# A change to a kernel

A Trainium2 kernel in raw Bass. Each change is traced through the code before it is run; then its result is given, and at the end why.

## The inputs

From the reference program:

~~~python
kernel_name = 'mk_macaron_d1_jaxref_r4_90f700'
~~~

The reference program's inputs, by name, type and shape:

~~~text
L0_attn_hidden: float32 [4, 1024, 256]
L0_attn_norm1_w: float32 [256]
L0_attn_norm2_w: float32 [256]
L0_attn_g_wq: float32 [256, 256]
L0_attn_g_kv_down: float32 [256, 64]
L0_attn_g_k_up: float32 [64, 64]
L0_attn_g_v_up: float32 [64, 64]
L0_attn_g_wo: float32 [256, 256]
L0_attn_l_wq: float32 [256, 256]
L0_attn_l_wk: float32 [256, 64]
L0_attn_l_wv: float32 [256, 64]
L0_attn_l_wo: float32 [256, 256]
L0_ffn_sim_matrix: float32 [256, 8]
L0_ffn_gates: float32 [8]
L0_ffn_q_proj: float32 [8, 256, 128]
L0_ffn_k_proj: float32 [8, 256, 128]
L0_ffn_v_proj: float32 [8, 256, 128]
L0_ffn_o_proj: float32 [8, 128, 256]
~~~

## The kernel

This version passes the check below. Parts that the changes do not touch are left out, as marked.

~~~python
import concourse.bass as bass
from concourse import mybir
from contextlib import ExitStack
P = 128
B, S, C = 4, 1024, 256
TILES = S // P
CT = C // P
HALF = 512
E, D = 8, 128
H, KVH, HD = 16, 4, 16
LAT = 64
WIN = 64
QK = (H + KVH) * HD
QKV = QK + KVH * HD
GW = LAT + H * HD
LW = QKV
AW = GW + LW + 2 * C
SPAN = P + WIN
XM = 4
PR = 6
LAG = 2
MASKED = -30000.0
K_ID, K_NEG, K_WIN, K_TRI8, K_COS = 0, 128, 256, 256 + SPAN, 256 + SPAN + 64
K_TRI = K_COS + 4 * 64
K_ALL = K_TRI + 128
F32, F16, F32R, I32 = mybir.dt.float32, mybir.dt.float16, mybir.dt.float32r, mybir.dt.int32
ALU, ACT, AX = mybir.AluOpType, mybir.ActivationFunctionType, mybir.AxisListType
class Mem:
    def __init__(self, nc, ctx):
        def sb(name, shape, dt=F32):
            return ctx.enter_context(nc.sbuf_tensor(name, shape, dt))
        self.const = sb("const", [P, K_ALL])
        self.ident16 = sb("ident16", [P, P], F16)
        self.zeros16 = sb("zeros16", [P, P], F16)
        self.win16 = sb("win16", [P, 2, SPAN], F16)
        self.tri16 = sb("tri16", [P, P], F16)
# ... lines 37 to 39 left out
        self.o_lo = sb("o_lo", [P, E * C], F32R)
        self.a_hi = sb("a_hi", [P, CT, AW], F32R)
        self.a_lo = sb("a_lo", [P, CT, AW], F32R)
        self.kv_up = sb("kv_up", [LAT, 2 * KVH * HD])
        self.sn_hi = sb("sn_hi", [P, CT, E], F32R)
        self.sn_lo = sb("sn_lo", [P, CT, E], F32R)
        self.sig = sb("sig", [P, E])
        self.norm_w = sb("norm_w", [P, 2, CT])
        self.xa = sb("xa", [P, TILES, C])
# ... lines 49 to 61 stand in the diff
        assert (word + words) * 4 <= self.arena_bytes, (name, word + words)
        self.views += 1
        return self.nc.alloc_sbuf_tensor_at(f"{name}_{self.views}", [P, n], dt, offset=self.base + 4 * word, align_bytes=4)[:]
    def carve(self, *parts):
        word, views = 0, {}
        for name, n, dt in parts:
            views[name] = self.at(name, word, n, dt)
            word += n // 2 if dt == F16 else n
        return views
class Chain:
    def __init__(self, eng, sem):
        self.eng, self.sem, self.n = eng, sem, 0
    def done(self, ins):
        self.n += 1
        ins.then_inc(self.sem, 1)
    def wait(self):
        self.eng.wait_ge(self.sem, self.n)
    def link(self, ins):
        self.done(ins)
        self.wait()
def semaphores(nc, ctx, stage, names):
    return {name: ctx.enter_context(nc.semaphore(f"{stage}_{name}")) for name in names.split()}
def rsqrt(nc, chain, out, t, x):
    chain.link(nc.vector.tensor_scalar(t.bitcast(I32), x.bitcast(I32), 1, None, ALU.logical_shift_right))
    chain.link(nc.vector.tensor_scalar(out.bitcast(I32), t.bitcast(I32), -1.0, float(0x5F3759DF), ALU.mult, ALU.add))
    for _ in range(3):
        chain.link(nc.vector.scalar_tensor_tensor(t, out, -0.5, out, ALU.mult, ALU.mult))
        chain.link(nc.vector.tensor_tensor(t, t, x, ALU.mult))
        last = nc.vector.scalar_tensor_tensor(out, t, 1.5, out, ALU.add, ALU.mult)
        chain.link(last)
SETUP_SEMS = "const w oo aw misc cast stage hi chain pchain pre sq exp"
def setup(nc, m, q, ins):
# ... lines 94 to 101 left out
    with nc.Block() as block:
        @block.sync
        def _(sp):
            sp.dma_start(m.const[:], ins["const"]).then_inc(q["const"], 16)
            sp.dma_start(sim, ins["L0_ffn_sim_matrix"].rearrange("(t p) e -> p t e", p=P)).then_inc(q["misc"], 16)
# ... lines 107 to 110 left out
            sp.dma_start(gt, ins["L0_ffn_gates"].partition_broadcast(P)).then_inc(q["misc"], 16)
            for i, n in enumerate(("q", "k", "v")):
                sp.dma_start(wst[:, i], ins[f"L0_ffn_{n}_proj"].rearrange("e (t p) d -> p (e t) d", p=P)).then_inc(q["w"], 16)
            sp.dma_start(v["ost"].rearrange("p (e c) -> p e c", e=E),
                         ins["L0_ffn_o_proj"].rearrange("e d c -> d e c")).then_inc(q["oo"], 16)
# ... lines 116 to 128 left out
        def _(act):
# ... lines 130 to 137 left out
            nc.scalar.activation(gt, gt, ACT.Exp, scale=-1.0).then_inc(q["exp"], 1)
            act.wait_ge(q["w"], 48)
            nc.scalar.copy(m.w_hi[:], wst).then_inc(q["hi"], 1)
            act.wait_ge(q["oo"], 16)
            nc.scalar.copy(m.o_hi[:], v["ost"]).then_inc(q["hi"], 1)
            act.wait_ge(q["cast"], 4)
            nc.scalar.copy(m.a_hi[:], ast).then_inc(q["hi"], 1)
        @block.vector
        def _(dve):
            chain = Chain(dve, q["chain"])
            dve.wait_ge(q["misc"], 64)
            nc.vector.tensor_tensor(sq, sim, sim, ALU.mult).then_inc(q["sq"], 1)
            dve.wait_ge(q["const"], 16)
# ... lines 151 to 161 left out
            for t in range(CT):
                for i, (a, n) in enumerate(((0, GW), (GW, LW))):
                    nc.vector.tensor_scalar(ast[:, t, a:a + n], ast[:, t, a:a + n], m.norm_w[:, i, t:t + 1], None,
                                            ALU.mult).then_inc(q["cast"], 1)
# ... lines 166 to 168 left out
            dve.wait_ge(q["hi"], 1)
            nc.vector.tensor_tensor(m.w_lo[:], wst, m.w_hi[:].bitcast(F32), ALU.subtract)
            dve.wait_ge(q["hi"], 2)
            nc.vector.tensor_tensor(m.o_lo[:], v["ost"], m.o_hi[:].bitcast(F32), ALU.subtract)
            dve.wait_ge(q["hi"], 3)
# ... lines 174 to 181 left out
def layernorm(nc, m, dve, chain, x, out, ready, done):
    var, rstd, t_ = (m.small[:, i, :] for i in (0, 1, 4))
    for h in range(2):
        ready(h)
        r = slice(4 * h, 4 * h + 4)
        for t in range(4 * h, 4 * h + 4):
            chain.done(nc.vector.bn_stats(m.stats[:, t, :], x[:, t, :]))
        chain.wait()
        for t in range(4 * h, 4 * h + 4):
            chain.done(nc.vector.bn_aggr(m.mv[:, t, :], m.stats[:, t, :]))
        chain.wait()
        chain.link(nc.vector.tensor_scalar(var[:, r], m.mv[:, r, 1], 1e-5, None, ALU.add))
        rsqrt(nc, chain, rstd[:, r], t_[:, r], var[:, r])
# ... lines 195 to 200 stand in the diff
                                  m.const[:, K_ID:K_ID + P])
    return ins
def three_pass(nc, out, w_hi, w_lo, x_hi, x_lo, first, last):
    nc.tensor.matmul(out, w_hi, x_hi, start=first, stop=False)
    nc.tensor.matmul(out, w_lo, x_hi, start=False, stop=False)
    return nc.tensor.matmul(out, w_hi, x_lo, start=False, stop=last)
def ffn(nc, m, q, b, x_dram, out_dram, first):
    x, out = (m.xa, m.xb) if first else (m.xb, m.xa)
    v = m.carve(("xmh", XM * CT * HALF, F32R), ("xml", XM * CT * HALF, F32R), ("qt", S, F32), ("kt", S, F32),
# ... lines 210 to 222 left out
    qt, kt, vt, at_hi, at_lo, cnt, rsum, nmax, rinv = (v[n] for n in
        ("qt", "kt", "vt", "at_hi", "at_lo", "cnt", "rsum", "nmax", "rinv"))
    ps = m.ps
    var, rstd, ss, rn = (m.small[:, i, :] for i in range(4))
    XB = [0, 1]
    LG = 2
    MB = [2, 3]
    QB = [4, 5, 6]
    VB = [0, 3]
    EARLY = 2
    AB = [7, 4]
# ... lines 234 to 238 left out
    before = [sum(len(chunks(j)) for j in range(i)) for i in range(TILES + 1)]
    def scores_of(i):
        bank = score_bank(i)
        return (ps[:, bank:bank + 2, :] if i >= 4 else ps[:, bank:bank + 1, :]).rearrange("p b n -> p (b n)")
    early = {0: "v0", 1: "s0 s1", 2: "t0 s2", 3: "t1 s3", 4: "t2", 5: "t3 a0", 6: "o0", 7: "o1"}
# ... lines 244 to 248 left out
    with nc.Block() as block:
        @block.sync
        def _(sp):
            if first:
                for h, s in enumerate((q["x0"], q["x1"])):
                    sp.dma_start(x[:, 4 * h:4 * h + 4, :],
                                 x_dram[bass.ds(b, 1), h * HALF:(h + 1) * HALF, :].rearrange("b (t p) c -> p (b t) c", p=P)).then_inc(s, 16)
# ... lines 256 to 377 left out
            def exponentials(i):
                act.wait_ge(q["nm"], i + 1)
                if i >= 2:
                    act.wait_ge(q["ptc"], before[i - 1])
                nc.scalar.activation(pp[:, i % 2, 0:(i + 1) * P], scores_of(i)[:, 0:(i + 1) * P], ACT.Exp, bias=nmax[:, i:i + 1],
                                     accum_out=rsum[:, i:i + 1]).then_inc(q["exp"], 1)
# ... lines 384 to 393 left out
        def _(pe):
# ... lines 395 to 426 left out
            def values(h):
                pe.wait_ge(q["ev"], 3 * h + 3)
                for t in range(4):
                    last = nc.tensor.transpose(ps[:, VB[h], t * P:(t + 1) * P], vt[:, t * P:(t + 1) * P], m.const[:, K_ID:K_ID + P])
                last.then_inc(q["vt"], 1)
            def scores(i):
                pe.wait_ge(q["ev"], 6 if i >= 4 else 3)
                if i == 5:
                    pe.wait_ge(q["atl"], 1)
                if i >= 2:
                    pe.wait_ge(q["exp"], i - 1)
                n = (i + 1) * P
                for a in range(0, n, HALF):
                    z = min(n, a + HALF)
                    last = nc.tensor.matmul(ps[:, score_bank(i) + a // HALF, 0:z - a], qt[:, i * P:(i + 1) * P], kt[:, a:z],
                                            start=True, stop=True)
                last.then_inc(q["s"], 1)
            def turn_probs(j):
# ... lines 445 to 449 left out
                for c, (k0, k1) in enumerate(chunks(j)):
# ... lines 451 to 453 left out
                    for k in range(k0, k1):
                        last = nc.tensor.transpose(ps[:, probs_bank(n), (k - k0) * P:(k - k0 + 1) * P],
                                                   pp[:, j % 2, k * P:(k + 1) * P], m.const[:, K_ID:K_ID + P])
                    last.then_inc(q["ptc"], 1)
            def attend(h):
# ... lines 459 to 461 left out
                keys = 4 * h + 4
                for k in range(keys):
                    q0 = max(0, k - 4 * h) * P
                    last = nc.tensor.matmul(ps[:, AB[h], q0:HALF], vv[:, k, :], pt[h][:, k, q0:HALF], start=k == 0, stop=k == keys - 1)
                last.then_inc(q["pv"], 1)
            def outputs(j):
                pe.wait_ge(q["atl"], j // 4 + 1)
                if j == EARLY:
                    pe.wait_ge(q["v"], 2)
                for ep in range(4):
                    z = 4 * j + ep
                    if z >= 2:
                        pe.wait_ge(q["z"], 2 * (z - 1))
                    r, c = slice(j * P, (j + 1) * P), slice(2 * ep * C, (2 * ep + 2) * C)
                    three_pass(nc, ps[:, out_bank(z), :], at_hi[:, r], at_lo[:, r], m.o_hi[:, c], m.o_lo[:, c], True, True).then_inc(q["zz"], 1)
            work = {"v": values, "s": scores, "t": turn_probs, "a": attend, "o": outputs}
            pe.wait_ge(q["m"], 1)
            mask_rows(0)
            for n in range(2 * E):
                if n + 1 < 2 * E:
                    mask_rows(n + 1)
                project(n)
# ... lines 484 to 841 stand in the diff
        m = Mem(nc, ctx)
        qs = semaphores(nc, ctx, "setup", SETUP_SEMS)
        qf, qa = semaphores(nc, ctx, "ffn", FFN_SEMS), semaphores(nc, ctx, "att", ATT_SEMS)
        x = ins["L0_attn_hidden"]
        setup(nc, m, qs, ins)
        with nc.Fori(0, B) as b:
            ffn(nc, m, qf, b, x, out, True)
            clear(nc, qf)
# ... lines 850 to 874 left out
def kernel(**inputs):
# ... lines 876 to 879 left out
    arrays, ins = {}, {}
    for name in _INS:
        a = np.ascontiguousarray(inputs[name])
        arrays[f"in_{name}"] = a
        ins[name] = nc.dram_tensor(f"in_{name}", a.shape, mybir.dt.from_np(a.dtype), kind="ExternalInput").ap()
    arrays["in_const"] = constants()
    ins["const"] = nc.dram_tensor("in_const", (P, K_ALL), F32, kind="ExternalInput").ap()
# ... lines 887 to 890 left out
~~~

## The check

Each version is built for the chip and then run in the instruction-level simulator with its race detector on. The run must end, and the outputs must be finite and agree with the reference within bounds. A version can fail by a data race, a semaphore race, a deadlock, NaN or inf, wrong values, a read of memory that it has not written, or a refusal by the build. The simulator fills memory that was never written with NaN and refuses most reads of bytes that still belong to an earlier tile. The race detector takes semaphore waits and drains, with what follows from them, as order. Queue order serves between TensorE's matmuls and transposes, except in the row-tile case below; on another engine it does not order a compute instruction's write after an earlier compute instruction's read, whatever the distance. It also counts as data races, when nothing orders them, two engines on one PSUM bank and 32-partition quadrant, reads included; two matmuls from different row tiles of one tiling mode into one bank and quadrant; and two Pool instructions in which different Q7 cores both read or both write the same 16 partitions, the cores being counted from each operand's start partition. A wait on an engine's compute instruction covers its earlier compute instructions. Most reads of SBUF or PSUM bytes last written under another tensor's name are refused, padding included.

## Change 1, to the kernel above

~~~diff
--- before.py
+++ after.py
@@ -49,13 +49,16 @@
         self.xb = sb("xb", [P, TILES, C])
         self.xn = sb("xn", [P, TILES, C])
         self.xt_hi = sb("xt_hi", [P, CT, S], F32R)
+        lo_base = nc.sbuf_base
         self.xt_lo = sb("xt_lo", [P, CT, S], F32R)
         self.stats = sb("stats", [P, TILES, 6])
         self.mv = sb("mv", [P, TILES, 2])
         self.small = sb("small", [P, 8, TILES])
+        self.rc = sb("rc", [P, 16])
         self.arena_bytes = 78 * 1024
         self.nc, self.base, self.views = nc, nc.sbuf_base, 0
         sb("arena", [P, self.arena_bytes // 4])
+        self.at_xt_lo = nc.alloc_sbuf_tensor_at("at_xt_lo", [P, CT, S], F32, offset=lo_base, align_bytes=4)
         self.ps = ctx.enter_context(nc.psum_tensor("ps", [P, 8, HALF], F32))
     def at(self, name, word, n, dt=F32):
         words = n // 2 if dt == F16 else n
@@ -195,6 +198,10 @@
         for t in range(4 * h, 4 * h + 4):
             done(nc.vector.tensor_scalar(out[:, t, :], x[:, t, :], m.mv[:, t, 0:1], rstd[:, t:t + 1],
                                          ALU.subtract, ALU.mult))
+def normed_mean_square(nc, m, chain, out):
+    rstd = m.small[:, 1, :]
+    chain.link(nc.vector.tensor_tensor(out, m.mv[:, :, 1], rstd, ALU.mult))
+    chain.link(nc.vector.tensor_tensor(out, out, rstd, ALU.mult))
 def transpose_rows(nc, m, pe, src, h, ct, bank):
     for t in range(4):
         ins = nc.tensor.transpose(m.ps[:, bank, t * P:t * P + P], src[:, 4 * h + t, ct * P:ct * P + P],
@@ -484,358 +491,383 @@
                 if n >= E:
                     run(work, early[n - E])
             run(work, late)
-ATT_SEMS = ("chain pchain achain u ss xn tr hi lo lat pj qkv sqd rsq rsp qn hlh hl va kz qtr qt kt s e "
+ATT_SEMS = ("chain pchain u ss rs tr hi lo lat latc pj qkv sqd rsq rsp qn hlh hl va qkt qkc s e "
             "at att an tr2 hi2 lo2 o r used")
 def attention(nc, m, q, local):
-    v = m.carve(("qkv", TILES * QKV, F32), ("t", 4 * QK, F32), ("rot", TILES * QK, F32),
-                ("qe", 4 * H * 4 * HD, F16), ("ke", 4 * KVH * 8 * HD, F16), ("qt", TILES * S, F16), ("kz", KVH * 2 * S, F16),
-                ("va", TILES * KVH * 32, F32), ("sums", 4 * (H + KVH), F32), ("guess", 4 * (H + KVH), F32), ("norms", 4 * (H + KVH), F32))
+    HS = H + KVH
+    HP = TILES // 2
+    v = m.carve(("qkv", TILES * QKV, F32), ("rot", TILES * QK, F32), ("t", HP * QK, F32), ("qe", HP * H * 4 * HD, F16),
+                ("ke", HP * KVH * 8 * HD, F16), ("qt", TILES * S, F16), ("kt", KVH * S, F16), ("va", TILES * KVH * 32, F32),
+                ("sums", HP * HS, F32), ("guess", HP * HS, F32), ("norms", HP * HS, F32), ("early", 2 * HP * QK, F32))
     U = m.xa
     qkv = v["qkv"].rearrange("p (t n) -> p t n", t=TILES)
     rot = v["rot"].rearrange("p (t n) -> p t n", t=TILES)
-    qn = v["t"][:, 0:4 * H * HD].rearrange("p (n d) -> p n d", d=HD)
-    kn = v["t"][:, 4 * H * HD:].rearrange("p (n d) -> p n d", d=HD)
+    qn = v["t"][:, 0:HP * H * HD].rearrange("p (n d) -> p n d", d=HD)
+    kn = v["t"][:, HP * H * HD:].rearrange("p (n d) -> p n d", d=HD)
     qe = v["qe"].rearrange("p (n s d) -> p n s d", s=4, d=HD)
     ke = v["ke"].rearrange("p (n z s d) -> p n z s d", z=2, s=4, d=HD)
     qt = v["qt"].rearrange("p (r n) -> p r n", r=H // 2)
-    kz = v["kz"].rearrange("p (g s n) -> p g s n", g=KVH, s=2)
+    kt = v["kt"].rearrange("p (g n) -> p g n", g=KVH)
     va = v["va"].rearrange("p (t g d) -> p t g d", t=TILES, g=KVH)
-    pr = m.at("pr", 0, PR * 2 * HALF).rearrange("p (r j n) -> p r j n", r=PR, j=2)
-    at = m.at("at", TILES * QKV + 4 * QK + TILES * QK, 2 * HALF).rearrange("p (r n) -> p r n", r=2)
-    rc = m.at("rc", PR * 2 * HALF, 16).rearrange("p (t h) -> p t h", t=4)
-    lat_t = m.at("lat", TILES * QKV + 4 * QK, S)[0:LAT, :]
-    var, rstd, ss, rs = (m.small[:, i, :] for i in range(4))
+    place = [("early", 0), ("early", 1), ("qkv", 0), ("qkv", 1), ("qkv", 2), ("rot", 0)]
+    pr = [v[name][:, i * 2 * HALF:(i + 1) * 2 * HALF].rearrange("p (j n) -> p j n", j=2) for name, i in place]
+    rot_t = v["early"][:, 0:HP * QK]
+    qt_word = TILES * QKV + TILES * QK + HP * QK + HP * H * 2 * HD + HP * KVH * 4 * HD
+    squares = [v["early"][:, HP * QK:2 * HP * QK], m.at("sq1", qt_word, HP * QK)]
+    lat_t = m.at("lat", qt_word + HP * QK, S)[0:LAT, :]
+    row_junk = m.at("junk", qt_word, TILES * C).rearrange("p (t c) -> p t c", t=TILES)
+    at = [m.at_xt_lo[:, i, HALF:] for i in range(2)]
+    ms, ss, rs, guess8 = (m.small[:, i, :] for i in (6, 2, 3, 4))
+    rc = m.rc[:].rearrange("p (t h) -> p t h", t=4)
     ps, ps16 = m.ps, m.ps[:].bitcast(F16)
     cos = m.const[:, K_COS + 128 * local:K_COS + 128 * local + 64].rearrange("p (t f) -> p t f", t=TILES)
     sin = m.const[:, K_COS + 128 * local + 64:K_COS + 128 * local + 128].rearrange("p (t f) -> p t f", t=TILES)
-    HS = H + KVH
     def rotary(h):
-        r, shape = slice(4 * h, 4 * h + 4), [P, 4, HS, HD // 2]
+        r, shape = slice(HP * h, HP * h + HP), [P, HP, HS, HD // 2]
         pair = qkv[:, r, 0:QK].rearrange("p t (h f z) -> p t h f z", h=HS, z=2)
         to = rot[:, r, :].rearrange("p t (h f z) -> p t h f z", h=HS, z=2)
         cb, sb_ = (x[:, r, :].unsqueeze(2).to_broadcast(shape) for x in (cos, sin))
         return pair[:, :, :, :, 0], pair[:, :, :, :, 1], to, cb, sb_
     wo = GW + LW + (C if local else 0)
-    XB, JB, LB = [0, 1], [2, 3], [4, 5]
-    TB, KB = [4, 5], [6, 7]
+    XB, JB, LB = [0, 1, 6, 7], [2, 3], [4, 5]
+    QKB = [6, 4, 5, 7, 0, 1] + 6 * [7]
+    PIECES = [("k", 0), ("q", 0), ("q", 1), ("k", 2), ("q", 2), ("q", 3), ("k", 4), ("k", 6), ("q", 4), ("q", 5), ("q", 6), ("q", 7)]
     SB, VB, AB = [0, 2], [4, 5], 6
-    OB = [0, 1]
-    steps = []
-    for g in range(KVH):
-        if local:
-            for k in range(TILES):
-                steps.append((g, 0, k, None, k * P, min(SPAN, S - k * P), True))
-        else:
-            for h in range(2):
-                for k in range(4 * h + 4):
-                    for a in range(2):
-                        q0 = max(k * P, h * HALF)
-                        steps.append((g, h, k, a, q0, (h + 1) * HALF - q0, k >= 4 * h))
-    unit_end = {}
-    for n, (g, h, k, a, q0, w, diag) in enumerate(steps):
-        if local and k == 3:
-            unit_end[2 * g] = n + 1
-        if k == (TILES - 1 if local else 4 * h + 3):
-            unit_end[2 * g + (1 if local else h)] = n + 1
+    OUT = 7
+    steps, unit_end = [], []
     per = 1 if local else 2
+    for h in range(2):
+        for g in range(KVH):
+            for k in range(4 * h + 4):
+                a0, a1 = max(k * P, h * HALF), (h + 1) * HALF
+                if local:
+                    a1 = min(a1, k * P + SPAN)
+                for a in range(per):
+                    if a1 > a0:
+                        steps.append((g, h, k, a, a0, a1 - a0, a0 - k * P))
+            unit_end.append(len(steps))
+    plan, pending = [], []
+    side = [("q", j) for j in range(6, 12)]
+    start = 5 if not local else 6
+    for i, n in enumerate(range(0, len(steps) + LAG * per, per)):
+        if unit_end[3] <= n < unit_end[3] + per:
+            plan += side
+            side = []
+        if n < len(steps):
+            plan.append(("s", n))
+        if n >= LAG * per:
+            done = n - LAG * per + per
+            plan.append(("p", done - per))
+            plan += [("t", u) for u in pending]
+            if pending == [3]:
+                side = [("x", 0), ("x", 1)] + [("o", t) for t in range(4)]
+            pending = [u for u, end in enumerate(unit_end) if end == done]
+            plan += [("u", u) for u in pending]
+        if i >= start and side:
+            plan.append(side.pop(0))
+    plan += [("t", u) for u in pending] + side
+    def follow(work):
+        for kind, i in plan:
+            if kind in work:
+                work[kind](i)
     with nc.Block() as block:
         @block.gpsimd
         def _(pool):
             chain = Chain(pool, q["pchain"])
-            nc.gpsimd.memset(kz[64:128, :, 0, :], 0.0).then_inc(q["kz"], 1)
-            pool.wait_ge(q["kz"], 1)
-            nc.gpsimd.memset(kz[0:64, :, 1, :], 0.0).then_inc(q["kz"], 1)
-            pool.wait_ge(q["kz"], 2)
             chain.link(nc.gpsimd.memset(va, 0.0))
             chain.link(nc.gpsimd.memset(va[:, :, :, HD:HD + 1], 1.0))
             for h in range(2):
-                r = slice(4 * h, 4 * h + 4)
-                pool.wait_ge(q["qkv"], 4 * h + 4)
+                r = slice(HP * h, HP * h + HP)
+                pool.wait_ge(q["qkv"], HP * h + HP)
                 even, odd, to, cb, sb_ = rotary(h)
-                p1, p2 = (m.xn[:, i, :].rearrange("p t c -> p (t c)")[:, 0:2 * QK].rearrange("p (t h f) -> p t h f", t=4, h=HS)
+                p1, p2 = (m.xn[:, i, :].rearrange("p t c -> p (t c)")[:, 0:HP * QK // 2].rearrange("p (t h f) -> p t h f", t=HP, h=HS)
                           for i in (slice(0, 4), slice(4, 8)))
                 if h:
                     pool.wait_ge(q["rsp"], h)
-                elif not local:
-                    pool.wait_ge(q["pj"], TILES)
                 chain.done(nc.gpsimd.tensor_tensor(p1, even, sb_, ALU.mult))
                 chain.link(nc.gpsimd.tensor_tensor(p2, odd, cb, ALU.mult))
                 nc.gpsimd.tensor_tensor(to[:, :, :, :, 1], p1, p2, ALU.add).then_inc(q["rsp"], 1)
                 nc.gpsimd.tensor_copy(va[:, r, :, 0:HD], qkv[:, r, QK:].rearrange("p t (g d) -> p t g d", d=HD)).then_inc(q["va"], 1)
+            pool.wait_ge(q["qn"], 4)
+            pool.wait_ge(q["qkt"], 6)
+            for z in range(2):
+                nc.gpsimd.tensor_copy(ke[:, :, z, 0:2, :], kn.unsqueeze(2).to_broadcast([P, HP * KVH, 2, HD])).then_inc(q["hlh"], 1)
+            nc.gpsimd.tensor_copy(qe[:, :, 0::2, :], qn.unsqueeze(2).to_broadcast([P, HP * H, 2, HD])).then_inc(q["hlh"], 1)
+            if local:
+                for t in range(TILES):
+                    pool.wait_ge(q["r"], t + 1)
+                    nc.gpsimd.tensor_tensor(m.xb[:, t, :], m.xb[:, t, :], U[:, t, :], ALU.add)
         @block.vector
         def _(dve):
             chain = Chain(dve, q["chain"])
-            if not local:
+            if local:
+                dve.wait_ge(q["ss"], TILES)
+                chain.link(nc.vector.tensor_scalar(ms, ss, 1.0 / C, 1e-6, ALU.mult, ALU.add))
+            else:
                 layernorm(nc, m, dve, chain, m.xb, U, lambda h: None, lambda ins: ins.then_inc(q["u"], 1))
-            dve.wait_ge(q["ss"], TILES)
-            chain.link(nc.vector.tensor_scalar(ss, ss, 1.0 / C, 1e-6, ALU.mult, ALU.add))
-            rsqrt(nc, chain, rs, m.small[:, 4, :], ss)
-            for t in range(TILES):
-                nc.vector.tensor_scalar(m.xn[:, t, :], U[:, t, :], rs[:, t:t + 1], None, ALU.mult).then_inc(q["xn"], 1)
+                normed_mean_square(nc, m, chain, ms)
+                chain.link(nc.vector.tensor_scalar(ms, ms, 1e-6, None, ALU.add))
+            rsqrt(nc, chain, rs, guess8, ms)
+            dve.sem_inc(q["rs"], 1)
             for n in range(4):
                 h, ct = divmod(n, 2)
                 r = slice(h * HALF, (h + 1) * HALF)
                 dve.wait_ge(q["hi"], n + 1)
-                nc.vector.tensor_tensor(m.xt_lo[:, ct, r], ps[:, XB[ct], :], m.xt_hi[:, ct, r].bitcast(F32),
+                nc.vector.tensor_tensor(m.xt_lo[:, ct, r], ps[:, XB[n], :], m.xt_hi[:, ct, r].bitcast(F32),
                                         ALU.subtract).then_inc(q["lo"], 1)
             def rope(h):
-                r = slice(4 * h, 4 * h + 4)
                 even, odd, to, cb, sb_ = rotary(h)
-                t1 = v["t"][:, 0:2 * QK].rearrange("p (t h f) -> p t h f", t=4, h=HS)
-                t2 = v["t"][:, 2 * QK:].rearrange("p (t h f) -> p t h f", t=4, h=HS)
-                dve.wait_ge(q["qkv"], 4 * h + 4)
-                if h == 0 and not local:
-                    dve.wait_ge(q["pj"], TILES)
-                if h == 1:
-                    dve.wait_ge(q["hl"], 3)
+                t1, t2 = (rot_t[:, i * HP * QK // 2:(i + 1) * HP * QK // 2].rearrange("p (t h f) -> p t h f", t=HP, h=HS) for i in range(2))
+                dve.wait_ge(q["qkv"], HP * h + HP)
+                if h:
+                    dve.wait_ge(q["rsq"], h)
                 chain.done(nc.vector.tensor_tensor(t1, even, cb, ALU.mult))
                 chain.link(nc.vector.tensor_tensor(t2, odd, sb_, ALU.mult))
                 nc.vector.tensor_tensor(to[:, :, :, :, 0], t1, t2, ALU.subtract).then_inc(q["rsq"], 1)
+            sums, guess, norms = (v[n_] for n_ in ("sums", "guess", "norms"))
+            def head_sums(h):
                 dve.wait_ge(q["sqd"], h + 1)
-                sums, guess, norms = (v[n_] for n_ in ("sums", "guess", "norms"))
-                chain.link(nc.vector.tensor_reduce(sums, v["t"].rearrange("p (n d) -> p n d", d=HD), AX.X, ALU.add))
+                chain.link(nc.vector.tensor_reduce(sums, squares[h].rearrange("p (n d) -> p n d", d=HD), AX.X, ALU.add))
+            def head_norms(h):
                 chain.link(nc.vector.tensor_scalar(sums, sums, 1.0 / HD, 1e-6, ALU.mult, ALU.add))
                 rsqrt(nc, chain, norms, guess, sums)
-                nv = norms.rearrange("p (t h) -> p t h", t=4)
-                for o, h0, hn in ((qn, 0, H), (kn, H, KVH)):
-                    nc.vector.tensor_tensor(o.rearrange("p (t h) d -> p t h d", t=4),
-                                            rot[:, r, h0 * HD:(h0 + hn) * HD].rearrange("p t (h d) -> p t h d", d=HD),
-                                            nv[:, :, h0:h0 + hn].unsqueeze(3).to_broadcast([P, 4, hn, HD]), ALU.mult).then_inc(q["qn"], 1)
+                dve.wait_ge(q["rsq"], h + 1)
+                dve.wait_ge(q["rsp"], h + 1)
+                nv = norms.rearrange("p (t h) -> p t h", t=HP)
+                for o, h0, hn in ((kn, H, KVH), (qn, 0, H)):
+                    nc.vector.tensor_tensor(o.rearrange("p (t h) d -> p t h d", t=HP),
+                                            rot[:, HP * h:HP * h + HP, h0 * HD:(h0 + hn) * HD].rearrange("p t (h d) -> p t h d", d=HD),
+                                            nv[:, :, h0:h0 + hn].unsqueeze(3).to_broadcast([P, HP, hn, HD]), ALU.mult).then_inc(q["qn"], 1)
             def low_parts(h):
-                dve.wait_ge(q["hlh"], 3 * (h + 1))
-                nc.vector.tensor_tensor(qe[:, :, 1::2, :], qn.unsqueeze(2).to_broadcast([P, 4 * H, 2, HD]), qe[:, :, 0::2, :],
+                dve.wait_ge(q["hlh"], 3 * h + 2)
+                for z in range(2):
+                    nc.vector.tensor_tensor(ke[:, :, z, 2:4, :], kn.unsqueeze(2).to_broadcast([P, HP * KVH, 2, HD]),
+                                            ke[:, :, z, 0:2, :], ALU.subtract).then_inc(q["hl"], 1)
+                dve.wait_ge(q["hlh"], 3 * h + 3)
+                nc.vector.tensor_tensor(qe[:, :, 1::2, :], qn.unsqueeze(2).to_broadcast([P, HP * H, 2, HD]), qe[:, :, 0::2, :],
                                         ALU.subtract).then_inc(q["hl"], 1)
-                for z in range(2):
-                    nc.vector.tensor_tensor(ke[:, :, z, 2:4, :], kn.unsqueeze(2).to_broadcast([P, 4 * KVH, 2, HD]),
-                                            ke[:, :, z, 0:2, :], ALU.subtract).then_inc(q["hl"], 1)
-            def take_q(h):
-                for t in range(4 * h, 4 * h + 4):
-                    dve.wait_ge(q["qtr"], t + 1)
-                    nc.vector.tensor_copy(qt[:, :, t * P:(t + 1) * P],
-                                          ps16[:, TB[t % 2], :].rearrange("p (r n) -> p r n", n=P)).then_inc(q["qt"], 1)
+            def take_piece(j):
+                kind, t = PIECES[j]
+                dve.wait_ge(q["qkt"], j + 1)
+                if kind == "q":
+                    ins = nc.vector.tensor_copy(qt[:, :, t * P:(t + 1) * P], ps16[:, QKB[j], :].rearrange("p (r n) -> p r n", n=P))
+                else:
+                    ins = nc.vector.tensor_copy(kt[:, :, t * P:(t + 2) * P].rearrange("p g (t n) -> p t g n", t=2),
+                                                ps16[:, QKB[j], :].rearrange("p (t g n) -> p t g n", t=2, n=P))
+                ins.then_inc(q["qkc"], 1)
             rope(0)
+            head_sums(0)
+            head_norms(0)
+            rope(1)
+            head_sums(1)
             low_parts(0)
-            rope(1)
-            take_q(0)
+            for j in (1, 2, 4, 5):
+                take_piece(j)
+            head_norms(1)
             low_parts(1)
-            take_q(1)
-            def unit_out(n):
-                g, h = divmod(n, 2)
-                dve.wait_ge(q["used"], unit_end[n])
-                nc.vector.tensor_copy(at[:, n % 2], ps[:, VB[n % 2], :]).then_inc(q["at"], 1)
-            def unit_norm(n):
-                g, h = divmod(n, 2)
-                dve.wait_ge(q["att"], n + 1)
+            def unit_out(u):
+                dve.wait_ge(q["used"], unit_end[u])
+                if u >= 2:
+                    dve.wait_ge(q["att"], u - 1)
+                nc.vector.tensor_copy(at[u % 2], ps[:, VB[u % 2], :]).then_inc(q["at"], 1)
+            def unit_norm(u):
+                h, g = divmod(u, KVH)
+                dve.wait_ge(q["att"], u + 1)
                 a = ps[:, AB, :].rearrange("p (t h d) -> p t h d", t=4, h=4)
                 chain.link(nc.vector.reciprocal(rc, a[:, :, :, HD]))
                 nc.vector.tensor_tensor(m.xn[:, 4 * h:4 * h + 4, g * 64:(g + 1) * 64].rearrange("p t (h d) -> p t h d", d=HD),
                                         a[:, :, :, 0:HD], rc.unsqueeze(3).to_broadcast([P, 4, 4, HD]), ALU.mult).then_inc(q["an"], 1)
-            for u in range(2 * KVH):
-                if u >= 1:
-                    unit_norm(u - 1)
-                unit_out(u)
-            unit_norm(2 * KVH - 1)
-            for n in range(4):
-                h, ct = divmod(n, 2)
-                r = slice(h * HALF, (h + 1) * HALF)
+            def take_rows(n):
+                dve.wait_ge(q["tr2"], n + 1)
+                r = slice(0, HALF)
+                nc.vector.tensor_copy(m.xt_hi[:, n, r], ps[:, OUT, :]).then_inc(q["hi2"], 1)
                 dve.wait_ge(q["hi2"], n + 1)
-                nc.vector.tensor_tensor(m.xt_lo[:, ct, r], ps[:, 6 + ct, :], m.xt_hi[:, ct, r].bitcast(F32),
+                nc.vector.tensor_tensor(m.xt_lo[:, n, r], ps[:, OUT, :], m.xt_hi[:, n, r].bitcast(F32), ALU.subtract).then_inc(q["lo2"], 1)
+            def add_output(t):
+                dve.wait_ge(q["o"], t + 1)
+                o = ps[:, OUT, (t % 2) * C:(t % 2 + 1) * C] if t < 4 else ps[:, t % 2, 0:C]
+                nc.vector.tensor_tensor(U[:, t, :], U[:, t, :], o, ALU.add).then_inc(q["r"], 1)
+            follow({"u": unit_out, "t": unit_norm, "q": take_piece, "x": take_rows, "o": add_output})
+            for ct in range(2):
+                dve.wait_ge(q["hi2"], ct + 3)
+                nc.vector.tensor_tensor(m.xt_lo[:, ct, HALF:], ps[:, VB[ct], :], m.xt_hi[:, ct, HALF:].bitcast(F32),
                                         ALU.subtract).then_inc(q["lo2"], 1)
-            for t in range(TILES):
-                dve.wait_ge(q["o"], t + 1)
-                add = nc.vector.tensor_tensor(U[:, t, :], U[:, t, :], ps[:, OB[t % 2], 0:C], ALU.add)
-                add.then_inc(q["r"], 1)
-                if local:
-                    dve.wait_ge(q["r"], t + 1)
-                    nc.vector.tensor_tensor(m.xb[:, t, :], m.xb[:, t, :], U[:, t, :], ALU.add)
+            for t in range(4, TILES):
+                add_output(t)
         @block.scalar
         def _(act):
-            for t in range(TILES):
-                if not local:
-                    act.wait_ge(q["u"], t + 1)
-                if t:
-                    act.wait_ge(q["ss"], t)
-                nc.scalar.activation(v["t"][:, 0:C], U[:, t, :], ACT.Square, accum_out=ss[:, t:t + 1]).then_inc(q["ss"], 1)
-            for n in range(4):
+            def take_row_half(n):
                 h, ct = divmod(n, 2)
                 act.wait_ge(q["tr"], n + 1)
-                nc.scalar.copy(m.xt_hi[:, ct, h * HALF:(h + 1) * HALF], ps[:, XB[ct], :]).then_inc(q["hi"], 1)
-            if not local:
-                for h in range(2):
+                nc.scalar.copy(m.xt_hi[:, ct, h * HALF:(h + 1) * HALF], ps[:, XB[n], :]).then_inc(q["hi"], 1)
+            if local:
+                for t in range(TILES):
+                    nc.scalar.activation(row_junk[:, t, :], U[:, t, :], ACT.Square, accum_out=ss[:, t:t + 1]).then_inc(q["ss"], 1)
+                    if t % 4 == 3:
+                        take_row_half(t // 4)
+                for n in range(2, 4):
+                    take_row_half(n)
+            else:
+                for n in range(4):
+                    take_row_half(n)
+            act.wait_ge(q["rs"], 1)
+            for h in range(2):
+                if not local:
                     act.wait_ge(q["lat"], h + 1)
-                    nc.scalar.copy(lat_t[:, h * HALF:(h + 1) * HALF], ps[0:LAT, LB[h], :]).then_inc(q["achain"], 1)
-            for t in range(TILES):
-                act.wait_ge(q["pj"], t + 1)
-                nc.scalar.copy(qkv[:, t, :], ps[:, JB[t % 2], 0:QKV]).then_inc(q["qkv"], 1)
-            def squares(h):
-                act.wait_ge(q["rsq"], h + 1)
-                act.wait_ge(q["rsp"], h + 1)
-                nc.scalar.activation(v["t"].rearrange("p (t n) -> p t n", t=4), rot[:, 4 * h:4 * h + 4, :], ACT.Square).then_inc(q["sqd"], 1)
-            def high_parts(h):
-                act.wait_ge(q["qn"], 2 * (h + 1))
-                if h:
-                    act.wait_ge(q["qtr"], 4)
-                nc.scalar.copy(qe[:, :, 0::2, :], qn.unsqueeze(2).to_broadcast([P, 4 * H, 2, HD])).then_inc(q["hlh"], 1)
-                for z in range(2):
-                    nc.scalar.copy(ke[:, :, z, 0:2, :], kn.unsqueeze(2).to_broadcast([P, 4 * KVH, 2, HD])).then_inc(q["hlh"], 1)
-            def take_k(h):
-                for t in range(4 * h, 4 * h + 4):
-                    act.wait_ge(q["qtr"], t + 1)
-                    kp = ps16[:, KB[t % 2], 0:HALF].rearrange("p (g n) -> p g n", n=P)
-                    for s in range(2):
-                        half = slice(64 * s, 64 * s + 64)
-                        nc.scalar.copy(kz[half, :, s, t * P:(t + 1) * P], kp[half]).then_inc(q["kt"], 1)
-            squares(0)
-            high_parts(0)
-            squares(1)
-            act.wait_ge(q["kz"], 2)
-            take_k(0)
-            high_parts(1)
-            take_k(1)
-            for n, (g, h, k, a, q0, w, diag) in enumerate(steps):
-                act.wait_ge(q["s"], n + 1)
-                if n >= PR:
-                    act.wait_ge(q["used"], n - PR + 1)
-                if n == 0:
-                    act.wait_ge(q["hl"], 6)
-                    act.wait_ge(q["va"], 2)
-                w_ = 2 * w if local else w
-                nc.scalar.activation(pr[:, n % PR, :, 0:w_], ps[:, SB[n % 2]:SB[n % 2] + 2, 0:w_], ACT.Exp,
-                                     scale=float(HD) ** -0.5).then_inc(q["e"], 1)
-            for n in range(4):
-                h, ct = divmod(n, 2)
-                act.wait_ge(q["tr2"], n + 1)
-                nc.scalar.copy(m.xt_hi[:, ct, h * HALF:(h + 1) * HALF], ps[:, 6 + ct, :]).then_inc(q["hi2"], 1)
+                    nc.scalar.copy(lat_t[:, h * HALF:(h + 1) * HALF], ps[0:LAT, LB[h], :]).then_inc(q["latc"], 1)
+                for t in range(HP * h, HP * h + HP):
+                    act.wait_ge(q["pj"], t + 1)
+                    nc.scalar.activation(qkv[:, t, :], ps[:, JB[t % 2], 0:QKV], ACT.Copy, scale=rs[:, t:t + 1]).then_inc(q["qkv"], 1)
+                act.wait_ge(q["qkv"], HP * h + HP)
+                nc.scalar.activation(squares[h].rearrange("p (t n) -> p t n", t=HP), qkv[:, HP * h:HP * h + HP, 0:QK],
+                                     ACT.Square).then_inc(q["sqd"], 1)
+            act.wait_ge(q["qn"], 1)
+            for z in range(2):
+                nc.scalar.copy(ke[:, :, z, 0:2, :], kn.unsqueeze(2).to_broadcast([P, HP * KVH, 2, HD])).then_inc(q["hlh"], 1)
+            act.wait_ge(q["qn"], 2)
+            nc.scalar.copy(qe[:, :, 0::2, :], qn.unsqueeze(2).to_broadcast([P, HP * H, 2, HD])).then_inc(q["hlh"], 1)
+            for j in (0, 3):
+                t = PIECES[j][1]
+                act.wait_ge(q["qkt"], j + 1)
+                nc.scalar.copy(kt[:, :, t * P:(t + 2) * P].rearrange("p g (t n) -> p t g n", t=2),
+                               ps16[:, QKB[j], :].rearrange("p (t g n) -> p t g n", t=2, n=P)).then_inc(q["qkc"], 1)
+            act.wait_ge(q["va"], 2)
+            def exponentials(n0):
+                for n in range(n0, min(n0 + per, len(steps))):
+                    w = steps[n][5]
+                    act.wait_ge(q["s"], n + 1)
+                    if n >= PR:
+                        act.wait_ge(q["used"], n - PR + 1)
+                    w_ = 2 * w if local else w
+                    nc.scalar.activation(pr[n % PR][:, :, 0:w_], ps[:, SB[n % 2]:SB[n % 2] + 2, 0:w_], ACT.Exp,
+                                         scale=float(HD) ** -0.5).then_inc(q["e"], 1)
+            follow({"s": exponentials})
+            for ct in range(2):
+                act.wait_ge(q["tr2"], ct + 3)
+                nc.scalar.copy(m.xt_hi[:, ct, HALF:], ps[:, VB[ct], :]).then_inc(q["hi2"], 1)
         @block.tensor
         def _(pe):
             for n in range(4):
                 h, ct = divmod(n, 2)
-                pe.wait_ge(q["xn"], 4 * h + 4)
-                if n >= 2:
-                    pe.wait_ge(q["lo"], n - 1)
-                transpose_rows(nc, m, pe, m.xn, h, ct, XB[ct]).then_inc(q["tr"], 1)
-            pe.wait_ge(q["lo"], 4)
-            if not local:
-                for h in range(2):
+                if not local:
+                    pe.wait_ge(q["u"], 4 * h + 4)
+                transpose_rows(nc, m, pe, U, h, ct, XB[n]).then_inc(q["tr"], 1)
+            for h in range(2):
+                pe.wait_ge(q["lo"], 2 * h + 2)
+                if not local:
                     r = slice(h * HALF, (h + 1) * HALF)
                     for ct in range(CT):
                         last = three_pass(nc, ps[:, LB[h], :], m.a_hi[:, ct, 0:P], m.a_lo[:, ct, 0:P], m.xt_hi[:, ct, r],
                                           m.xt_lo[:, ct, r], ct == 0, ct == CT - 1)
                     last.then_inc(q["lat"], 1)
-            for t in range(TILES):
-                r = slice(t * P, (t + 1) * P)
-                if t >= 2:
-                    pe.wait_ge(q["qkv"], t - 1)
-                c0, n = (GW, QKV) if local else (LAT, H * HD)
-                for ct in range(CT):
-                    last = three_pass(nc, ps[:, JB[t % 2], 0:n], m.xt_hi[:, ct, r], m.xt_lo[:, ct, r],
-                                      m.a_hi[:, ct, c0:c0 + n], m.a_lo[:, ct, c0:c0 + n], ct == 0, ct == CT - 1)
-                if not local:
-                    pe.wait_ge(q["achain"], t // 4 + 1)
-                    last = nc.tensor.matmul(ps[:, JB[t % 2], n:QKV], lat_t[:, r], m.kv_up[:], start=True, stop=True)
-                last.then_inc(q["pj"], 1)
-            for t in range(TILES):
-                pe.wait_ge(q["hl"], 3 * (t // 4 + 1))
-                if t >= 2:
-                    pe.wait_ge(q["qt"], t - 1)
-                    pe.wait_ge(q["kt"], 2 * (t - 1))
-                for j in range(H // 2):
-                    src = qe[:, (t % 4) * H + 2 * j:(t % 4) * H + 2 * j + 2].rearrange("p h s d -> p (h s d)")
-                    nc.tensor.transpose(ps16[:, TB[t % 2], j * P:(j + 1) * P], src, m.ident16[:])
-                for g in range(KVH):
-                    src = ke[:, (t % 4) * KVH + g].rearrange("p z s d -> p (z s d)")
-                    last = nc.tensor.transpose(ps16[:, KB[t % 2], g * P:(g + 1) * P], src, m.ident16[:])
-                last.then_inc(q["qtr"], 1)
-            pe.wait_ge(q["qt"], TILES)
-            pe.wait_ge(q["kt"], 2 * TILES)
-            pe.wait_ge(q["va"], 2)
-            def scores(n):
-                g, h, k, a, q0, w, diag = steps[n]
-                if n >= 2:
-                    pe.wait_ge(q["e"], n - 1)
-                keys, banks = slice(k * P, (k + 1) * P), (SB[n % 2], SB[n % 2] + 1)
-                for i in range(2):
+                for t in range(4 * h, 4 * h + 4):
+                    r = slice(t * P, (t + 1) * P)
+                    if t >= 2:
+                        pe.wait_ge(q["qkv"], t - 1)
+                    c0, n = (GW, QKV) if local else (LAT, H * HD)
+                    for ct in range(CT):
+                        last = three_pass(nc, ps[:, JB[t % 2], 0:n], m.xt_hi[:, ct, r], m.xt_lo[:, ct, r],
+                                          m.a_hi[:, ct, c0:c0 + n], m.a_lo[:, ct, c0:c0 + n], ct == 0, ct == CT - 1)
+                    if not local:
+                        pe.wait_ge(q["latc"], h + 1)
+                        last = nc.tensor.matmul(ps[:, JB[t % 2], n:QKV], lat_t[:, r], m.kv_up[:], start=True, stop=True)
+                    last.then_inc(q["pj"], 1)
+            def turn_piece(j):
+                kind, t = PIECES[j]
+                pe.wait_ge(q["hl"], 3 * (t // HP) + (2 if kind == "k" else 3))
+                if j >= 6:
+                    pe.wait_ge(q["qkc"], j)
+                if kind == "q":
+                    for i in range(H // 2):
+                        n = (t % HP) * H + 2 * i
+                        src = qe[:, n:n + 2].rearrange("p h s d -> p (h s d)")
+                        last = nc.tensor.transpose(ps16[:, QKB[j], i * P:(i + 1) * P], src, m.ident16[:])
+                else:
+                    for i in range(2 * KVH):
+                        src = ke[:, (t % HP) * KVH + i].rearrange("p z s d -> p (z s d)")
+                        last = nc.tensor.transpose(ps16[:, QKB[j], i * P:(i + 1) * P], src, m.ident16[:])
+                last.then_inc(q["qkt"], 1)
+            for j in range(6):
+                turn_piece(j)
+            pe.wait_ge(q["va"], 1)
+            def scores(n0):
+                g, h, k, a, q0, w, d = steps[n0]
+                pe.wait_ge(q["qkc"], 6 * (h + 1))
+                keys = slice(k * P, (k + 1) * P)
+                for n in range(n0, n0 + per):
+                    a = n - n0
+                    if n >= 2:
+                        pe.wait_ge(q["e"], n - 1)
+                    banks = (SB[n % 2], SB[n % 2] + 1)
+                    for i in range(2):
+                        rows = slice(64 * i, 64 * i + 64)
+                        if local:
+                            nc.tensor.matmul(ps[:, banks[i], 0:2 * w], m.ident16[:], m.win16[:, :, d:d + w], start=True, stop=False)
+                            for j in range(2):
+                                last = nc.tensor.matmul(ps[:, banks[i], j * w:(j + 1) * w], kt[rows, g, keys],
+                                                        qt[rows, 2 * g + j, q0:q0 + w], start=False, stop=j == 1)
+                        else:
+                            c = 0
+                            if d == 0:
+                                c = P
+                                nc.tensor.matmul(ps[:, banks[i], 0:P], m.ident16[:], m.tri16[:], start=True, stop=False)
+                                last = nc.tensor.matmul(ps[:, banks[i], 0:P], kt[rows, g, keys], qt[rows, 2 * g + a, q0:q0 + P],
+                                                        start=False, stop=True)
+                            if c < w:
+                                last = nc.tensor.matmul(ps[:, banks[i], c:w], kt[rows, g, keys], qt[rows, 2 * g + a, q0 + c:q0 + w],
+                                                        start=True, stop=True)
+                    last.then_inc(q["s"], 1)
+            def products(n0):
+                g, h, k, a, q0, w, d = steps[n0]
+                u = h * KVH + g
+                first = n0 == (unit_end[u - 1] if u else 0)
+                if first and h and g == 0:
+                    pe.wait_ge(q["va"], 2)
+                if first and u >= 2:
+                    pe.wait_ge(q["at"], u - 1)
+                if first and local:
+                    nc.tensor.matmul(ps[:, VB[u % 2], :], m.zeros16[:], m.zeros16[:].unsqueeze(1).to_broadcast([P, 4, P]),
+                                     start=True, stop=True)
+                pe.wait_ge(q["e"], n0 + per)
+                for hd in range(4):
+                    pair, i = divmod(hd, 2)
+                    o = ps[32 * hd:32 * hd + 32, VB[u % 2], q0 - h * HALF:q0 - h * HALF + w]
                     if local:
-                        nc.tensor.matmul(ps[:, banks[i], 0:2 * w], m.ident16[:], m.win16[:, :, 0:w], start=True, stop=False)
-                        for j in range(2):
-                            last = nc.tensor.matmul(ps[:, banks[i], j * w:(j + 1) * w], kz[:, g, j, keys],
-                                                    qt[:, 2 * g + i, q0:q0 + w], start=False, stop=j == 1)
+                        last = nc.tensor.matmul(o, va[:, k, g, :], pr[n0 % PR][:, i, pair * w:(pair + 1) * w],
+                                                start=False, stop=True, skip_group_check=True)
                     else:
-                        c = 0
-                        if diag:
-                            c = P
-                            nc.tensor.matmul(ps[:, banks[i], 0:P], m.ident16[:], m.tri16[:], start=True, stop=False)
-                            last = nc.tensor.matmul(ps[:, banks[i], 0:P], kz[:, g, i, keys], qt[:, 2 * g + a, q0:q0 + P],
-                                                    start=False, stop=True)
-                        if c < w:
-                            last = nc.tensor.matmul(ps[:, banks[i], c:w], kz[:, g, i, keys], qt[:, 2 * g + a, q0 + c:q0 + w],
-                                                    start=True, stop=True)
-                last.then_inc(q["s"], 1)
-            def free_bank(u):
-                if u >= 2:
-                    pe.wait_ge(q["at"], u - 1)
-            def products(n0):
-                g, h, k, a, q0, w, diag = steps[n0]
-                n1 = n0 + per - 1
-                pe.wait_ge(q["e"], n1 + 1)
-                val = va[:, k, g, :]
-                if local:
-                    if k == 0:
-                        for u in (2 * g, 2 * g + 1):
-                            free_bank(u)
-                            nc.tensor.matmul(ps[:, VB[u % 2], :], m.zeros16[:], m.zeros16[:].unsqueeze(1).to_broadcast([P, 4, P]),
-                                             start=True, stop=True)
-                    pieces = [(q0, min(q0 + w, HALF))] if q0 < HALF else [(q0, q0 + w)]
-                    if q0 < HALF < q0 + w:
-                        pieces.append((HALF, q0 + w))
-                    for a0, a1 in pieces:
-                        for hd in range(4):
-                            x = pr[:, n0 % PR, hd // 2, (hd % 2) * w + a0 - q0:(hd % 2) * w + a1 - q0]
-                            last = nc.tensor.matmul(ps[32 * hd:32 * hd + 32, VB[a0 // HALF], a0 % HALF:a0 % HALF + a1 - a0], val, x,
-                                                    start=False, stop=True, skip_group_check=True)
-                else:
-                    u = 2 * g + h
-                    if k == 0:
-                        free_bank(u)
-                    for hd in range(4):
-                        x = pr[:, (n0 + hd // 2) % PR, hd % 2, 0:w]
-                        last = nc.tensor.matmul(ps[32 * hd:32 * hd + 32, VB[u % 2], q0 - h * HALF:HALF], val, x,
-                                                start=k == 0, stop=k == 4 * h + 3)
-                return last
+                        last = nc.tensor.matmul(o, va[:, k, g, :], pr[(n0 + pair) % PR][:, i, 0:w], start=k == 0, stop=k == 4 * h + 3)
+                last.then_inc(q["used"], per)
             def turn(u):
                 pe.wait_ge(q["at"], u + 1)
                 if u:
                     pe.wait_ge(q["an"], u)
                 for t in range(4):
-                    last = nc.tensor.transpose(ps[:, AB, t * P:(t + 1) * P], at[:, u % 2, t * P:(t + 1) * P], m.const[:, K_ID:K_ID + P])
+                    last = nc.tensor.transpose(ps[:, AB, t * P:(t + 1) * P], at[u % 2][:, t * P:(t + 1) * P], m.const[:, K_ID:K_ID + P])
                 last.then_inc(q["att"], 1)
-            pending = []
-            for n in range(0, len(steps) + LAG * per, per):
-                for i in range(n, min(n + per, len(steps))):
-                    scores(i)
-                if n >= LAG * per:
-                    used = n - LAG * per + per
-                    products(used - per).then_inc(q["used"], per)
-                    while pending:
-                        turn(pending.pop(0))
-                    pending = [u for u, end in unit_end.items() if end == used]
-            while pending:
-                turn(pending.pop(0))
-            pe.wait_ge(q["an"], 2 * KVH)
-            for n in range(4):
-                h, ct = divmod(n, 2)
-                if n >= 2:
-                    pe.wait_ge(q["lo2"], n - 1)
-                transpose_rows(nc, m, pe, m.xn, h, ct, 6 + ct).then_inc(q["tr2"], 1)
-            pe.wait_ge(q["lo2"], 4)
-            for t in range(TILES):
+            def turn_rows(ct):
+                pe.wait_ge(q["an"], KVH)
+                if ct:
+                    pe.wait_ge(q["lo2"], ct)
+                transpose_rows(nc, m, pe, m.xn, 0, ct, OUT).then_inc(q["tr2"], 1)
+            def output(t):
                 r = slice(t * P, (t + 1) * P)
-                if t >= 2:
+                if t == 0:
+                    pe.wait_ge(q["lo2"], 2)
+                if t in (2, 3) or t >= 6:
                     pe.wait_ge(q["r"], t - 1)
+                o = ps[:, OUT, (t % 2) * C:(t % 2 + 1) * C] if t < 4 else ps[:, t % 2, 0:C]
                 for ct in range(CT):
-                    last = three_pass(nc, ps[:, OB[t % 2], 0:C], m.xt_hi[:, ct, r], m.xt_lo[:, ct, r],
+                    last = three_pass(nc, o, m.xt_hi[:, ct, r], m.xt_lo[:, ct, r],
                                       m.a_hi[:, ct, wo:wo + C], m.a_lo[:, ct, wo:wo + C], ct == 0, ct == CT - 1)
                 last.then_inc(q["o"], 1)
+            follow({"s": scores, "p": products, "t": turn, "q": turn_piece, "x": turn_rows, "o": output})
+            pe.wait_ge(q["an"], 2 * KVH)
+            for ct in range(2):
+                transpose_rows(nc, m, pe, m.xn, 1, ct, VB[ct]).then_inc(q["tr2"], 1)
+            pe.wait_ge(q["lo2"], 4)
+            for t in range(4, TILES):
+                output(t)
 def build(nc, ins, out):
     ctx = ExitStack()
     with ctx:
~~~

### Trace

1. Hunks.
- `Mem`: records `lo_base`, adds `rc` [P,16], and adds `at_xt_lo`, an F32 alias [P,CT,S] over the bytes of `xt_lo`.
- New `normed_mean_square` reads `mv` and `small[:,1]`.
- `ATT_SEMS`: adds `rs latc qkt qkc`, drops `achain xn kz qtr qt kt`.
- `attention` carve: reordered, `kz` replaced by `kt`, `early` added. `pr` becomes slices of `early/qkv/rot`; `sq1`, `lat` and `junk` lie over `qt`; `at` lies in `at_xt_lo[:, i, HALF:]`.
- Banks: `XB=[0,1,6,7]`, `QKB`, `SB=[0,2]`, `VB=[4,5]`, `AB=6`, `OUT=7`. A shared `plan` orders the work.
- Pool, DVE, ACT and PE bodies are rewritten; score matmuls use 64-row operands.

2. Arena in words: qkv 3072, rot 2560, t 1280, qe 2048, ke 1024, qt 4096, kt 2048, va 1024, 3×80, early 2560. The total is 19952 words, 79808 bytes, against 78×1024 = 79872, so the assert holds with 64 bytes over. `qt_word` = 3072+2560+1280+2048+1024 = 9984, the start of `qt`. `sq1` spans 9984–11264, `lat` 11264–12288, `junk` 9984–12032, all inside `qt`.

3. Global projections. Banks 0,1,6,7 are each written once, then read by ACT (`tr`) and DVE (`hi`). PE waits `q["lo"], 2*h+2`. The `JB` banks are reused under `pe.wait_ge(q["qkv"], t - 1)`. `lat_t` is read under `latc >= h+1`. `rs` comes from a linked chain before `dve.sem_inc(q["rs"], 1)`, and ACT waits for it. `layernorm` still reads `small[:,1]` when `normed_mean_square` starts, which also only reads it. Pool writes `m.xn` after `qkv >= 4` and no longer meets a transpose of `xn`. These accesses are ordered.

4. Rotary on Pool. At h=1, `rsp >= 1` covers the add that read p1 and p2. The `va` copy follows linked memsets. The later `ke`/`qe` writes wait `qn >= 4` and `qkt >= 6`. `qn >= 4` comes from DVE after `low_parts(0)`, so it covers DVE's reads of `ke` and `qe`.

5. Does `head_norms(1)` overwrite `qn/kn` while `low_parts(0)` still reads them? The linked `tensor_scalar(sums...)` waits on a later DVE instruction, which covers the earlier ones. ACT's reads are covered by `hlh >= 3`. The `hlh` increments run ACT 1–3, then Pool 4–6 after `qn >= 4`, so they form one order.

6. `sq1` lies over `qt`. ACT writes it at h=1, and `head_sums(1)` reads it in a linked reduce before DVE's `take_piece(1)` writes `qt`. PE reads `lat` before `qkt` is incremented, so that alias is closed by `dve.wait_ge(q["qkt"], j + 1)`.

7. `qkc` counts: ACT increments for j=0 and j=3, DVE for j=1,2,4,5 and then 6–11. `scores` waits `qkc >= 6`. Piece 6 is turned by PE only after `pe.wait_ge(q["qkc"], 6)`, so the seventh increment cannot come early and 6 means exactly the first six. From then on the waits are `qkc >= j` on a single producer. The first six increments come from two engines in free order, but no wait names a value from 1 to 5.

8. `pr` aliases at the first exponentials, behind `s >= 1` and hence `qkc >= 6`. `pr[0]` covers `early[0:1024]`, which is `rot_t`, read by `rope(1)` before DVE's `take_piece`; that is covered. `pr[2..4]` cover `qkv`, covered by `va >= 2`, by the DVE order, and by `sqd >= 2` through `head_sums(1)`. `pr[5]` is `rot[0:1024]`, tiles 0–3 only (4×320 = 1280), last read in `head_norms(0)`. `head_norms(1)` reads `rot[1280:]`, which is disjoint.

9. Score matmuls. For each n the loop `for i in range(2)` sets `rows = slice(64 * i, 64 * i + 64)` and writes `banks[i]`. Row tile 0 goes to `SB[n%2]` and row tile 64 to `SB[n%2]+1`. Of the score matmuls' 64-row writes, bank 0 and bank 2 receive only row tile 0, banks 1 and 3 only row tile 64. The mask matmul with `ident16` uses 128 rows, another tiling mode. The Trainium skill, "PSUM — Partial Sum Buffer", forbids different row tiles in one bank at once, and no bank receives two from these score matmuls. With d=0 the second `start=True` at columns 128:w comes after the first group has stopped.

10. Head mapping, global. `qt` block r holds heads 2r and 2r+1 in rows 0:64 and 64:128, and both halves of `kt` are equal. Step a, bank i gives head 4g+2a+i. In `products`, `pair, i = divmod(hd, 2)` reads `pr[(n0+pair)%PR][:, i]`, which is head 4g+hd. For local, bank i column block j is head 4g+2j+i, read as `[:, i, pair*w:...]`, which agrees.

11. Global plan. The h=0 units have 8 steps (`unit_end` 8,16,24,32) and the h=1 units 16 (48…96). The side pieces pop at i=5…10, before n=32. `unit_out(0)` comes at n=10 (i=5, done=8), ahead of `("q",6)`. At n=34 `pending=[3]`; at n=36 `("t",3)` is placed and the side becomes x0,x1,o0..o3.

12. Who owns the bytes of `at`? `unit_out` writes `at_xt_lo[:, u%2, HALF:]`. PE last read `xt_lo[:, :, 512:]` in the projections, covered by `used`. `turn` reads the bytes under the name `at_xt_lo`, after that write. The tail rewrites `m.xt_lo[:, ct, HALF:]` after `hi2 >= ct+3`, which follows `tr2` and `an >= 8`. `output(0..3)` reads only columns below 512.

13. Bank 7 in the output phase. `turn_rows(0)` writes it after piece 11 was copied: n=32 waited `qkc >= 12`. x1 waits `lo2 >= 1`, o0 waits `lo2 >= 2`. Then `output(t)` writes `ps[:, OUT, (t % 2) * C:(t % 2 + 1) * C]`, and `add_output(t)` reads the same slice after `o >= t+1`. So o0 writes columns 0:256 and DVE reads them, while o1 writes columns 256:512 of the same bank on all 128 partitions.

14. Is o1 ordered after `add_output(0)`? `output(1)` has no wait: `if t == 0` and `if t in (2, 3) or t >= 6` both miss t=1. The side pops one item per trip: x0 at n=36, x1 at 38, o0 at 40, o1 at 42. Between o0 and o1 PE runs `scores(42)`, waiting on `qkc >= 12` and `e`, and `products(38)`. That step is not first in unit 4 (32–47), so it waits on `e` alone. `e` comes from ACT, which waits on `s` and `used`, both from PE. No chain passes through DVE's `r`. The Trainium skill, "PSUM — Partial Sum Buffer", states that two engines on one bank × quadrant collide even at disjoint columns. The DVE read of o0 and the PE write of o1 are unordered on bank 7.

15. The later trips repeat it. o2 waits `r >= 1`, which covers `add_output(0)` only, while `add_output(1)` reads bank 7; o3 waits `r >= 2` against `add_output(2)`. In the tail, t=4,5 write banks 0 and 1 after `products` waited on the last `e`, and t≥6 waits `r >= t-1` on separate banks, which holds.

16. The call order of `attention` and the setup of `win16` are left out; the local variant runs the same `output` and `add_output` lines.

17. No earlier certain fault appeared in space, aliases, row tiles or `qkc`. The missing order between the PE write of o1 and the DVE read of o0 on bank 7 exists on every schedule, since no semaphore links them. The run should stop there with a PSUM bank conflict reported as a data race.

Verdict before the run: it fails with a data race (chance of passing: 4 in 100).

### Result

The version failed with a data race.

~~~text
PsumBankConflict: PSUM bank conflict (core 0): PE WRITE(ps) and the earlier DVE READ(ps) both use PSUM bank 7, partitions 0-31, and nothing orders them: the earlier instruction is DVE instruction #392 and engine PE is only synchronized with DVE instructions through #391.
Prior Instruction I-1798 : DVE TensorTensor wait:S[att_o]>=1 out=[dt.float32@xa_set:[[2048, 128], [1, 256]]] in=[dt.float32@xa_set:[[2048, 128], [1, 256]], dt.float32@ps_set+3584:[[4096, 128], [1, 256]]] op=AluOpType.add  update:S[att_r]++1
Current Instruction I-2822 :  PE Matmult out=[dt.float32@ps_set+3840:[[4096, 128], [1, 256]]] in=[dt.float32r@a_hi_set+704:[[2432, 128], [1, 256]], dt.float32r@xt_hi_set+128:[[2048, 128], [1, 128]]] start_tensor_calc=True stop_tensor_calc=False tile_size=(128, 128) tile_position=(0, 0) 
~~~

## Trying a fix

Steps 14 and 15 found this fault. DVE #392 (I-1798) is `add_output(0)`, which reads bank 7 at offset 3584; PE's I-2822 is `output(1)`, writing it at 3840. PE was synchronized only through #391. Outputs 1, 2 and 3 each need `q["r"]` at `t`.

~~~diff
--- before.py
+++ after.py
@@ -855,6 +855,6 @@
                 if t == 0:
                     pe.wait_ge(q["lo2"], 2)
-                if t in (2, 3) or t >= 6:
-                    pe.wait_ge(q["r"], t - 1)
+                if 1 <= t < 4 or t >= 6:
+                    pe.wait_ge(q["r"], t if t < 4 else t - 1)
                 o = ps[:, OUT, (t % 2) * C:(t % 2 + 1) * C] if t < 4 else ps[:, t % 2, 0:C]
                 for ct in range(CT):
~~~

Each later write of bank 7 now follows the previous addition's read. The new risk is deadlock, but DVE and PE follow one plan in which `add_output(t - 1)` precedes `output(t)` and needs only earlier PE work. The tail keeps its counts, and banks 0 and 1 were released by the last `e`. No memory is added. A second fault in the rewritten local pass or unprinted setup remains possible, since the first run may have stopped before it. Chance of passing: 82 in 100.

The patched version passed the check.

The pass confirms that waiting for `q["r"]` at `t` closes the reported pair and shows no deadlock; the patched version was not run on a chip. This is a cure: each of outputs 1 to 3 is held until the addition before it has read bank 7. It gives up overlap between the two halves. Filling both halves before one addition would need fewer handovers. The waits at 2 and 3 were not tested alone.

## Why change 1 failed

Two engines must be ordered per PSUM bank and 32-partition quadrant, even when they touch disjoint columns. The check states this, and so does the Trainium skill, "PSUM — Partial Sum Buffer". Before the change, `OB[t % 2]` with `OB = [0, 1]` gave neighbouring tiles separate banks, so waiting for `r` at `t - 1` from t=2 was enough. On a chip an overlap in time could raise `PSUM_COLLISION` and return wrong read data.

The trace in hindsight. Step 14 decided it, by finding that no chain between the two outputs passes through `r`; step 13 supplied the shared bank. The plan positions in step 11, n=10, 34 and 36, hold on recount for the global pass.

Step 15 extended the fault to outputs 2 and 3. The failing run stopped before them, and the patched version mends all three together, so no run showed those two alone. Step 16 named lines that are left out, and these did not bear on the verdict; its point that the local variant runs the same `output` and `add_output` lines holds in the printed diff.

To carry over. When two output tiles are packed into column halves of one PSUM bank, check for every tile index that the PE write waits for the DVE read of the other half, or that this read waits for both writes, since ordering is needed per bank × quadrant and not per address.
